# A change to a kernel

A Trainium2 kernel in raw Bass. Each change is traced through the code before it is run; then its result is given, and at the end why.

## The inputs

From the reference program:

~~~python
kernel_name = 'mk_seq_preln_d1_jaxref_r4_4f9719'
~~~

The reference program's inputs, by name, type and shape:

~~~text
L0_attn_x: float32 [8, 512, 256]
L0_attn_Wq: float32 [256, 256]
L0_attn_bq: float32 [256]
L0_attn_Wk: float32 [256, 256]
L0_attn_bk: float32 [256]
L0_attn_Wv: float32 [256, 256]
L0_attn_bv: float32 [256]
L0_attn_Wo: float32 [256, 256]
L0_attn_bo: float32 [256]
L0_ffn_gate_w: float32 [16, 256]
L0_ffn_Wg: float32 [16, 1024, 256]
L0_ffn_Wu: float32 [16, 1024, 256]
L0_ffn_Wd: float32 [16, 256, 1024]
L0_ffn_Sg: float32 [512, 256]
L0_ffn_Su: float32 [512, 256]
L0_ffn_Sd: float32 [256, 512]
~~~

## The kernel

This version passes the check below. Parts that the changes do not touch are left out, as marked.

~~~python
from contextlib import ExitStack
import numpy as np
import concourse.bass as bass
from concourse import mybir
F32 = mybir.dt.float32
F32R = mybir.dt.float32r
BF16 = mybir.dt.bfloat16
I32 = mybir.dt.int32
U32 = mybir.dt.uint32
ALU = mybir.AluOpType
ACT = mybir.ActivationFunctionType
AX = mybir.AxisListType.X
P = 128
B, S, D = 8, 512, 256
T = B * S
NH, DH = 16, 16
WIN = 64
KD = D // P
NT = S // P
E, I, IS = 16, 1024, 512
CAP = T * 2 // E
BITS = 30
PER = BITS // (B - 2)
CT = CAP // P
KI, KS_ = I // P, IS // P
EPS = 1e-5
SCALE = DH ** -0.5
NEG = -1e30
HQ = 4
# ... lines 30 to 36 stand in the diff
LO = [0] + [P * i - WIN for i in range(1, NT)]
HI = [S] + [min(P * i + P + WIN, S) for i in range(1, NT)]
W = [h - l for l, h in zip(LO, HI)]
WZ = [w + 2 for w in W]
SIDE = ZC + 1
FAR = [0, WIN + SIDE, WIN, WIN]
UPPER = [0, SIDE, SIDE, ZC]
def three(h_l, h_r, l_l, l_r):
    return ((h_l, h_r), (h_l, l_r), (l_l, h_r))
def is_peeled(step, n):
    return isinstance(step, int) and step < n
def wait_alone(eng, tally, sem, value):
    eng.wait_ge(sem, value)
    eng.sem_inc(tally[eng.engine], 1)
def build(nc, d):
    with ExitStack() as ctx:
        def sem(name):
# ... lines 54 to 60 stand in the diff
        d["ht"] = scratch("h_t", (B, P, KD, S))
        ident = ctx.enter_context(nc.sbuf_tensor("ident", [P, P], F32))
        bias = ctx.enter_context(nc.sbuf_tensor("bias_qk", [P, 2, KD], F32))
        eps = ctx.enter_context(nc.sbuf_tensor("eps", [P, 1], F32))
# ... lines 65 to 72 stand in the diff
        project(nc, d, sem, tally, ident, bias, eps, ks, qs, v, mask, ident16)
        attend(nc, d, sem, tally, ks, qs, v, mask, ident16)
        att.close()
        mlp(nc, d, sem, tally, ident, eps)
def mlp(nc, d, sem, tally, ident, eps):
    TT = T // P
    with ExitStack() as ctx:
        def sb(name, shape, dt=F32):
            return ctx.enter_context(nc.sbuf_tensor(name, shape, dt))
        group = sb("group", [P, TT, E, CT], BF16)
        wparts = sb("wparts", [P, TT, E, 3], BF16)
        pm = sb("pm", [P, TT, E], BF16)
        probs = sb("probs", [P, NT, B, E])
        seg = sb("seg_probs", [P, S])
        cur = sb("cur", [P, 1], I32)
        blk = sb("blk", [P, P])
        before = sb("before", [P, P])
        lists = ExpertLists(nc, ctx, sem, pm, group, wparts)
        with ExitStack() as early:
            ht_b = early.enter_context(nc.sbuf_tensor("ht_b", [P, 3, 2, KD, S], F32R))
        weights = ExpertWeights(nc, ctx, sem)
# ... lines 94 to 96 left out
def project(nc, d, sem, tally, ident, bias, eps, ks, qs, vs, mask, ident16):
    with ExitStack() as ctx:
        def sb(name, shape, dt=F32):
            return ctx.enter_context(nc.sbuf_tensor(name, shape, dt))
        w32 = sb("wqkv", [P, 3, KD, D])
        w_hi = sb("wqkv_hi", [P, 3, KD, D], F32R)
        w_lo = sb("wqkv_lo", [P, 3, KD, D], F32R)
        bv = sb("bv", [P, D])
        x = sb("x", [P, 2, NT, D])
        xn = sb("xn", [P, 2, NT, D])
# ... lines 107 to 112 left out
        qk = sb("qk", [P, 2, 4, KD, NT, ZC], F32R)
        m32 = sb("mask32", [P, S + WZ[1]])
        ps_t = ctx.enter_context(nc.psum_tensor("ps_t", [P, KD, S], F32))
        ps_qk = ctx.enter_context(nc.psum_tensor("ps_qk", [P, 4, S], F32))
        ps_v = ctx.enter_context(nc.psum_tensor("ps_v", [P, 2, 2, D], F32))
        w_in = sem("p_w_in")
        i_in = sem("p_i_in")
        m_in = sem("p_m_in")
        x_in = [sem("p_x_in0"), sem("p_x_in1")]
        whi = sem("p_whi")
        ready = sem("p_ready")
# ... lines 124 to 133 left out
        qhi_s = sem("p_qhi")
        qlo_s = sem("p_qlo")
        z_s = sem("p_z")
        v_s = sem("p_v")
        vev_s = sem("p_vev")
        out_s = [sem("p_out0"), sem("p_out1")]
        with nc.Block() as block:
            @block.sync
            def _(sp):
                sp.dma_start(x[:, 0], d["x"][0]).then_inc(x_in[0], 16)
                sp.dma_start(ident[:], d["ident"]).then_inc(i_in, 16)
                for n, w in enumerate(("Wq", "Wk", "Wv")):
                    sp.dma_start(w32[:, n], d[w]).then_inc(w_in, 16)
                sp.dma_start(bias[:, 0], d["bq"]).then_inc(w_in, 16)
                sp.dma_start(bias[:, 1], d["bk"]).then_inc(w_in, 16)
                sp.dma_start(bv[:], d["bv"]).then_inc(w_in, 16)
                sp.dma_start(x[:, 1], d["x"][1]).then_inc(x_in[1], 16)
                sp.dma_start(m32[:], d["mask"]).then_inc(m_in, 16)
                def step(i, h, more):
                    b = i * 2 + h
                    if more:
# ... lines 155 to 182 stand in the diff
                    pool.tensor_copy(rows[:, :, :, P], rows[:, :, 0, 0:1].to_broadcast([P, 4 * KD, NT])).then_inc(z_s, 1)
            @block.scalar
            def _(act):
                act.wait_ge(ready, 1)
                def std_of(b):
                    act.wait_ge(mv_s, b * NT + NT)
                    act.activation(std[:], mv[:, :, 1], ACT.Sqrt, bias=eps[:, 0:1]).then_inc(std_s, 1)
                def hi_parts(b, h):
                    act.wait_ge(tr_s, b + 1)
                    act.activation(xt_hi[:, h], ps_t[:], ACT.Copy).then_inc(thi_s, 1)
                def qk_hi(b, h, first):
# ... lines 194 to 200 stand in the diff
                std_of(0)
                act.wait_ge(w_in, 16 * 6)
                act.activation(w_hi[:], w32[:], ACT.Copy).then_inc(whi, 1)
                hi_parts(0, 0)
                def step(b, h, first, more):
                    if more:
                        std_of(b + 1)
                    qk_hi(b, h, first)
                    if more:
                        hi_parts(b + 1, 1 - h)
                step(0, 0, True, True)
                step(1, 1, True, True)
                with act.Fori(1, B // 2 - 1) as i:
                    step(i * 2, 0, False, True)
                    step(i * 2 + 1, 1, False, True)
                step(B - 2, 0, False, True)
                step(B - 1, 1, False, False)
            @block.vector
            def _(dve):
                def norm(i, h, b, first):
                    dve.wait_ge(x_in[h], i * 16 + 16)
# ... lines 222 to 231 left out
                    for t in range(NT):
                        last = dve.tensor_scalar(xn[:, h, t], x[:, h, t], mv[:, t, 0:1], rstd[:, t:t + 1],
                                                 ALU.subtract, ALU.mult)
# ... lines 235 to 239 left out
                def qk_lo(b, h):
                    for n in range(4):
                        w, m = n // 2, n % 2
                        dve.wait_ge(qhi_s, b * 4 + (n + 1))
                        dve.scalar_tensor_tensor(out=qk[:, h, 2 * w + 1, m, :, 0:P], in0=ps_qk[:, n].rearrange("p (k i) -> p k i", i=P),
                                                 scalar=bias[:, w, m:m + 1], in1=qk[:, h, 2 * w, m, :, 0:P].bitcast(F32),
                                                 op0=ALU.add, op1=ALU.subtract).then_inc(qlo_s, 1)
                def v_out(b):
                    for n in range(2):
                        dve.wait_ge(v_s, b * 2 + (n + 1))
                        dve.tensor_tensor(vs[:, bass.ds(b * NT + 2 * n, 2), :], ps_v[:, n],
                                          bv[:].unsqueeze(1).to_broadcast([P, 2, D]), ALU.add).then_inc(vev_s, 1)
# ... lines 252 to 269 left out
            def _(pe):
# ... lines 271 to 278 left out
                def q_and_k(b, h, first):
                    pe.wait_ge(tlo_s, b + 1)
                    for n in range(4):
# ... lines 282 to 284 left out
                        ms = slice(m * P, (m + 1) * P)
# ... lines 286 to 291 left out
                def v(b, h, first):
                    for n in range(2):
                        if not first:
                            pe.wait_ge(vev_s, b * 2 + (n - 1))
                        for j in range(2):
                            t = 2 * n + j
                            ts = slice(t * P, (t + 1) * P)
                            k_n = 0
                            for k in range(KD):
                                for l, r in three(xt_hi[:, h, k, ts], w_hi[:, 2, k], xt_lo[:, h, k, ts], w_lo[:, 2, k]):
                                    last = pe.matmul(ps_v[:, n, j], l, r, start=k_n == 0, stop=k_n == 3 * KD - 1)
                                    k_n += 1
                        last.then_inc(v_s, 1)
                pe.wait_ge(i_in, 16)
                transposes(0, 0, True)
                pe.wait_ge(wlo, 1)
                def step(b, h, first, more):
                    q_and_k(b, h, first)
                    if more:
                        transposes(b + 1, 1 - h, False)
                    v(b, h, first)
                step(0, 0, True, True)
                step(1, 1, False, True)
                with pe.Fori(1, B // 2 - 1) as i:
                    step(i * 2, 0, False, True)
                    step(i * 2 + 1, 1, False, True)
                step(B - 2, 0, False, True)
                step(B - 1, 1, False, False)
def attend(nc, d, sem, tally, ks, qs, vs, mask, ident16):
    with ExitStack() as ctx:
# ... lines 322 to 329 stand in the diff
        on = sb("on", [P, 2, S])
        DC = NH * S // P
        den = sb("den", [P, DC])
        ps_s = ctx.enter_context(nc.psum_tensor("ps_s", [P, RING, S], F32))
        ps_p = ctx.enter_context(nc.psum_tensor("ps_p", [P, 2, 2, S], F32))
        ps_o = ctx.enter_context(nc.psum_tensor("ps_o", [P, S], F32))
        qk_in = [sem(f"a_qk_in{s}") for s in range(UB)]
        ones_s = sem("a_ones")
        v_s = sem("a_v")
        m_in = [sem(f"a_m_in{s}") for s in range(UB)]
        sc_s = sem("a_sc")
        mx_s = sem("a_mx")
        neg_s = sem("a_neg")
        mt_s = sem("a_mt")
        st_s = sem("a_st")
# ... lines 345 to 350 stand in the diff
        rden_s = sem("a_rden")
        rden_out = sem("a_rden_out")
        SCORES = [(j, h) for j in range(NT) for h in range(HQ)]
        TJOBS = [(i, p) for i in range(NT) for p in range(HQ // 2)]
# ... lines 355 to 361 stand in the diff
            return tile[:, ZC * n - WIN - 1:ZC * n - WIN - 1 + WZ[n]]
        def tile_of(tile, n):
            return tile[:, ZC * n:ZC * n + P]
        with nc.Block() as block:
            @block.gpsimd
            def _(pool):
                def near_only(u, i):
                    pool.wait_ge(exp_s, u * SJ + 2 * (i + 1))
                    for n in range(W[i] // WIN):
                        first, sign = (n * (WIN + 1), 1) if n < 2 else (UPPER[i] + (n - 2) * (WIN + 1), -1)
                        part = pt[i][:, u % 2, :, first:first + WIN]
                        last = pool.affine_select(out=part, in_=part, pattern=[[0, HQ], [sign, WIN]], compare_op=ALU.is_ge,
                                                  fill=0.0, base=sign * (n % 2) * WIN, channel_multiplier=-sign)
                    last.then_inc(sel_s, 1)
                def take_v(u):
                    b, t = u // UB, u % UB
                    if u >= 2:
                        pool.wait_ge(av_s, u - 1)
                    src = vs[:, b * NT:(b + 1) * NT, t * HQ * DH:(t + 1) * HQ * DH].rearrange("p n (h c) -> p n h c", c=DH)
                    dst = vx[:, u % 2].rearrange("p n (h c) -> p n h c", c=VW)[:, :, :, 0:DH]
                    pool.tensor_copy(dst, src).then_inc(v_s, 1)
                pool.memset(vx[:], 1.0).then_inc(ones_s, 1)
                pool.wait_ge(ones_s, 1)
                for u in range(NU):
                    take_v(u)
                    for i in range(1, NT):
                        near_only(u, i)
            @block.sync
# ... lines 390 to 413 stand in the diff
                def load_den(b):
                    for s in range(2):
                        sp.wait_ge(out_s[s], 16 * (UB // 2) * (b + 1))
                    src = d["ot"][b].rearrange("t (h r) (c i) -> t h r c i", r=32, i=DC)[:, :, DH]
                    sp.dma_start(den[:], src).then_inc(den_in, 16)
                def store_rden(b):
                    sp.wait_ge(rden_s, b + 1)
                    sp.dma_start(d["rden"][b].rearrange("h (c i) -> (h c) i", i=DC), den[:]).then_inc(rden_out, 16)
                    sp.wait_ge(rden_out, b * 16 + 16)
                for u in range(UB):
                    load(u)
                m_rows(0)
                for u in range(NU):
                    b, t = u // UB, u % UB
                    if u + 1 < NU:
                        m_rows(u + 1)
                    if u + UB < NU:
                        sp.wait_ge(st_s, (u + 1) * SJ)
                        load(u + UB)
                    if u >= 1:
                        store(u - 1)
                    if b >= 1 and t == 1:
                        load_den(b - 1)
                    if b >= 1 and t == 3:
                        store_rden(b - 1)
                store(NU - 1)
                for h in range(2):
                    sp.wait_ge(out_s[h], 16 * NU // 2)
            @block.vector
            def _(dve):
                def maxima(u):
                    if u >= 2:
                        dve.wait_ge(neg_s, 2 * (u - 1))
                    for g, (j, h) in enumerate(SCORES):
# ... lines 448 to 464 stand in the diff
                for u in range(NU):
                    maxima(u)
                    if u >= 9 and u % UB == 1:
                        reciprocals((u - 9) // UB)
                reciprocals(B - 2)
            @block.scalar
            def _(act):
                def out_rows(u):
                    act.wait_ge(av_s, u + 1)
# ... lines 474 to 479 stand in the diff
                        if n == 0 and u >= 2:
                            act.wait_ge(av_s, u - 1)
                        dst, src = pt[i][:, u % 2, 2 * p:2 * p + 2], ps_p[:, n % 2]
                        if i in (1, 2):
                            dst = dst.rearrange("p r (s c) -> p r s c", s=2)[:, :, :, 0:ZC]
                            src = src[:, :, 0:2 * ZC].rearrange("p r (s c) -> p r s c", s=2)
                        elif i == NT - 1:
                            dst, src = dst[:, :, 0:WZ[i]], src[:, :, 0:WZ[i]]
# ... lines 488 to 493 stand in the diff
            def _(pe):
                def score(u, g):
                    b, t = u // UB, u % UB
                    j, h = SCORES[g]
                    n = u * SG + g
                    if g == 0:
# ... lines 500 to 508 stand in the diff
                    pe.matmul(out, q, k, start=True, stop=True).then_inc(sc_s, 1)
                def exponents(u, n):
# ... lines 511 to 517 stand in the diff
                        for r in range(2):
# ... lines 519 to 527 stand in the diff
                        else:
                            last = pe.matmul(out[:, 0:WZ[i]], k, window(q, i), start=True, stop=True)
                    last.then_inc(st_s, 1)
                def near(rows, v, p, i):
                    out = ps_o[rows, LO[i]:HI[i]]
                    if i < NT - 1:
                        pe.matmul(out.rearrange("p (k c) -> p k c", c=WIN), v,
                                  p.rearrange("p (k c) -> p k c", c=WIN + 1)[:, :, 0:WIN],
                                  start=False, stop=True, skip_group_check=True)
                    else:
                        pe.matmul(out[:, 0:WIN], v, p[:, 0:WIN], start=False, stop=True, skip_group_check=True)
                        pe.matmul(out[:, WIN:W[i]], v, p[:, WIN + 1:W[i] + 1], start=False, stop=True, skip_group_check=True)
                def times_v(u, i):
                    s = u % 2
                    if i == 0:
                        pe.wait_ge(exp_s, (u + 1) * SJ)
                        pe.wait_ge(v_s, u + 1)
                        if u >= 1:
                            pe.wait_ge(nrm_s, u)
                    else:
                        pe.wait_ge(sel_s, u * (NT - 1) + i)
                    for h in range(HQ):
                        rows, v = slice(32 * h, 32 * h + 32), vx[:, s, i, h * VW:(h + 1) * VW]
                        if i == 0:
                            pe.matmul(ps_o[rows, 0:N0], v, pt[0][:, s, h, 0:N0], start=True, stop=True, skip_group_check=True)
                        else:
                            near(rows, v, pt[i][:, s, h], i)
                    for h in range(HQ):
                        rows, v = slice(32 * h, 32 * h + 32), vx[:, s, i, h * VW:(h + 1) * VW]
                        if i == 0:
                            last = pe.matmul(ps_o[rows, N0:S], v[0:1], pt[0][0:1, s, h, N0:S], start=False, stop=True,
                                             skip_group_check=True)
                        else:
                            z = FAR[i]
                            last = pe.matmul(ps_o[rows, 0:1], v, pt[i][:, s, h, z:z + 1], start=False, stop=True,
# ... lines 563 to 569 left out
                for u in range(NU):
                    for n in range(SJ):
                        if u + 2 < NU:
# ... lines 573 to 577 left out
                for i in range(NT):
                    times_v(NU - 1, i)
def front(nc, d, sem, tally, ident, eps, group, wparts, pm, probs, seg_probs, cur, blk, before, lists, weights, ht_b):
    SWC = 2 * KD * IS + KS_ * D
# ... lines 582 to 584 left out
    wo32 = weights.w32[:, SWC:SWC + KD * D].rearrange("p (k n) -> p k n", k=KD)
    ga32 = weights.w32[:, SWC + KD * D:SWC + KD * (D + E)].rearrange("p (k n) -> p k n", k=KD)
    DC = NH * S // P
    with ExitStack() as ctx:
        def sb(name, shape, dt=F32):
            return ctx.enter_context(nc.sbuf_tensor(name, shape, dt))
        x1 = sb("x1", [P, T // P, D])
# ... lines 592 to 613 left out
        wo_hi = sb("wo_hi", [P, KD, D], F32R)
        wo_lo = sb("wo_lo", [P, KD, D], F32R)
        ga_hi = sb("ga_hi", [P, KD, E], F32R)
        ga_lo = sb("ga_lo", [P, KD, E], F32R)
        bo = sb("bo", [P, D])
# ... lines 619 to 623 left out
        with ExitStack() as late:
            def sl(name, shape):
                return late.enter_context(nc.sbuf_tensor(name, shape, F32))
            past = sl("past", [P, CT, T // P * E])
# ... lines 628 to 631 left out
            slot1 = sl("slot1", [P, T // P * E])
            jt = sl("jt", [P, T // P * E])
        ot = sb("ot", [P, 2, KD, S])
        rd = sb("rd", [P, KD, S])
        hn = sb("hn", [P, 2, NT, D])
        ot_hi = sb("ot_hi", [P, KD, S], F32R)
        ot_lo = sb("ot_lo", [P, KD, S], F32R)
        ps_gu = ctx.enter_context(nc.psum_tensor("ps_gu", [P, 2, S], F32))
        ps_y = ctx.enter_context(nc.psum_tensor("ps_y", [P, S], F32))
        ps_t = ctx.enter_context(nc.psum_tensor("ps_t3", [P, KD, S], F32))
        ps_w0 = ctx.enter_context(nc.psum_tensor("ps_w", [P, 2, D], F32))
        ps_n = ctx.enter_context(nc.psum_tensor("ps_n", [P, S], F32))
        ps_c = ctx.enter_context(nc.psum_tensor("ps_c", [P, S], F32))
        ps_w = [ps_w0[:], ps_c[:].rearrange("p (j n) -> p j n", j=2)]
        ps_g = ps_n[:, 64:64 + NT * E].rearrange("p (t e) -> p t e", t=NT)
        LIST = slice(16, 16 + lists.COLS)
# ... lines 648 to 684 left out
        out_s = [sem("s_out0"), sem("s_out1")]
# ... lines 686 to 700 left out
        def ht(b, part):
            return ht_b[:, b - 3, part] if 3 <= b < 6 else ht_a[:, b % 3, part]
# ... lines 703 to 705 left out
        def down(w, k):
            o = 2 * KD * IS + k * D
            return w[:, o:o + D]
        def y_bank(b, t):
            return ps_t[:, 0, 0:D] if b >= 2 and t % 2 else ps_y[:, 0:D]
        with nc.Block() as block:
            @block.sync
            def _(sp):
                def load_ot(b):
                    if b >= 2:
                        sp.wait_ge(otlo_s, b - 1)
                    for k in range(KD):
                        for u in range(UB // KD):
                            src = d["ot"][b, k * (UB // KD) + u].rearrange("(h r) q -> h r q", r=32)[:, 0:DH]
                            sp.dma_start(ot[u * HQ * DH:(u + 1) * HQ * DH, b % 2, k], src).then_inc(ot_in[b % 2], 16)
                def load_rd(b):
                    if b >= 1:
                        sp.wait_ge(on_s, b)
                    for k in range(KD):
                        sp.dma_start(rd[:, k], d["rden"][b, k * (NH // KD):(k + 1) * (NH // KD), :].unsqueeze(1)
                                     .to_broadcast([NH // KD, DH, S])).then_inc(rd_in, 16)
# ... lines 727 to 736 left out
                den_rows = d["ot"][B - 1].rearrange("t (h r) (c i) -> t h r c i", r=32, i=DC)[:, :, DH]
# ... lines 738 to 758 left out
                def store(b):
                    sp.wait_ge(yev_s, b * NT + NT)
                    sp.dma_start(d["out"].rearrange("(b t p) n -> b p t n", t=NT, p=P)[b],
                                 x1[:, b * NT:(b + 1) * NT]).then_inc(out_s[b % 2], 16)
# ... lines 763 to 769 left out
                for h in range(2):
                    sp.wait_ge(out_s[h], 16 * (B // 2))
            @block.gpsimd
            def _(pool):
                def parts(b):
                    pool.wait_ge(othi_s, b + 1)
                    pool.tensor_tensor(ot_lo[:], ot[:, b % 2], ot_hi[:].bitcast(F32), ALU.subtract).then_inc(otlo_s, 1)
                def biased(b):
                    pool.wait_ge(x_in[b], 16)
                    xs = x1[:, b * NT:(b + 1) * NT]
                    pool.tensor_tensor(xs, xs, bo[:].unsqueeze(1).to_broadcast([P, NT, D]), ALU.add).then_inc(xb_s, 1)
# ... lines 781 to 786 left out
                for dst, src in ((wo32, "Wo"), (ga32, "gate"), (bo[:], "bo")):
                    pool.dma_start(dst, d[src]).then_inc(w_in, 16)
                for dst, src in ((sw32, "Sw"), (blk[:], "blk"), (before[:], "before")):
                    pool.dma_start(dst, d[src]).then_inc(sw_in, 16)
                pool.wait_ge(w_in, 48)
                parts(0)
                biased(0)
                parts(1)
# ... lines 795 to 797 left out
                parts(2)
                biased(2)
                biased(3)
                parts(3)
                low(0)
                low(1)
                parts(4)
# ... lines 805 to 807 left out
                parts(5)
# ... lines 809 to 811 left out
                parts(6)
                biased(7)
                low(5)
                parts(7)
# ... lines 816 to 835 left out
            def _(act):
                def ot_part(b):
# ... lines 838 to 840 left out
                    act.activation(ot_hi[:], ot[:, b % 2], ACT.Copy).then_inc(othi_s, 1)
# ... lines 842 to 844 left out
                def ht_part(b):
# ... lines 846 to 851 left out
                    act.activation(ht(b, 0), ps_t[:], ACT.Copy).then_inc(hthi_s, 1)
# ... lines 853 to 857 left out
                def high(g):
# ... lines 859 to 861 left out
                    act.activation(h_hi[:, g % HC], h32[:, g % 2], ACT.Copy).then_inc(hhi_s, 1)
                act.wait_ge(w_in, 48)
                act.activation(wo_hi[:], wo32, ACT.Copy).then_inc(whi, 1)
                act.activation(ga_hi[:], ga32, ACT.Copy).then_inc(whi, 1)
# ... lines 866 to 868 left out
                act.activation(sw_hi[:], sw32, ACT.Copy).then_inc(swhi, 1)
# ... lines 870 to 919 left out
            def _(dve):
                def divide(b):
                    dve.wait_ge(ot_in[b % 2], (b // 2 + 1) * 64)
                    dve.wait_ge(rd_in, (b + 1) * 32)
                    dve.tensor_tensor(ot[:, b % 2], ot[:, b % 2], rd[:], ALU.mult).then_inc(on_s, 1)
# ... lines 925 to 930 left out
                def norm(b):
# ... lines 932 to 944 left out
                    for t in range(NT):
                        last = dve.tensor_scalar(hn[:, b % 2, t], x1[:, b * NT + t, :], mv[:, t, 0:1], rstd[:, t:t + 1],
                                                 ALU.subtract, ALU.mult)
# ... lines 948 to 954 left out
                def h_of(g):
# ... lines 956 to 959 left out
                    dve.tensor_tensor(h32[:, g % 2], ge[:, g % 2], ps_gu[:, 1], ALU.mult).then_inc(h_s, 1)
# ... lines 961 to 970 left out
                def soften():
# ... lines 972 to 974 left out
                    dve.tensor_tensor(gl[:].rearrange(flat), logits[:].rearrange(flat),
                                      gmax[:].unsqueeze(2).to_broadcast(wide), ALU.subtract).then_inc(soft_s, 1)
                def share():
# ... lines 978 to 982 left out
                    dve.tensor_tensor(probs[:].rearrange(flat), gl[:].rearrange(flat),
                                      gr[:].unsqueeze(2).to_broadcast(wide), ALU.mult).then_inc(soft_s, 1)
# ... lines 985 to 1000 left out
                def update(n):
                    dve.wait_ge(tot_s, n + 1)
                    dve.tensor_scalar(hit[:], ps_c[:, 0:1], float(CAP), bits_f[:, n:n + 1], ALU.is_ge,
                                      ALU.mult).then_inc(hit_s, 1)
# ... lines 1005 to 1028 left out
                def choose_equal():
                    dve.wait_ge(seg_n_s, 2)
                    done(dve.tensor_scalar(need[:], ps_n[:, 0:1], -1.0, float(CAP), ALU.mult, ALU.add))
                    done(dve.tensor_scalar(need[:], need[:], ps_n[:, 1:2], None, ALU.subtract))
                    done(dve.scalar_tensor_tensor(out=equal[:], in0=run[:], scalar=need[:, 0:1], in1=equal[:],
                                                  op0=ALU.is_le, op1=ALU.mult))
# ... lines 1035 to 1039 left out
                def number_all():
                    dve.wait_ge(seg_n_s, 3)
                    done(dve.scalar_tensor_tensor(out=run[:], in0=run[:], scalar=ps_n[:, 2:3], in1=above[:],
                                                  op0=ALU.add, op1=ALU.mult))
# ... lines 1044 to 1053 left out
                def slot_row():
                    done(dve.tensor_scalar(past[:, 0], jt[:], -float(P), -1.0, ALU.mult, ALU.add))
                    done(dve.tensor_tensor(pm[:].rearrange("p t e -> p (t e)"), slot1[:], past[:, 0], ALU.add))
                def slot_group():
                    spread = [P, T // P * E, CT]
                    done(dve.tensor_tensor(group[:].rearrange("p t e g -> p (t e) g"), jt[:].unsqueeze(2).to_broadcast(spread),
                                           lists.iota32[:, 0:CT].unsqueeze(1).to_broadcast(spread), ALU.is_equal))
# ... lines 1061 to 1179 left out
            def _(pe):
                def wo(b):
                    pe.wait_ge(otlo_s, b + 1)
                    for n in range(2):
                        if b >= 1:
                            pe.wait_ge(x1_s, b * 2 + (n - 1))
                        for j in range(2):
                            ts = slice((2 * n + j) * P, (2 * n + j + 1) * P)
# ... lines 1188 to 1201 left out
                def route(b):
# ... lines 1203 to 1205 left out
                    for t in range(NT):
                        ts = slice(t * P, (t + 1) * P)
# ... lines 1208 to 1236 left out
                def down_tile(b, t):
# ... lines 1238 to 1241 left out
                    ts = slice(t * P, (t + 1) * P)
# ... lines 1243 to 1374 left out
class ExpertLists:
# ... lines 1376 to 1378 left out
    TILES = T // P
    def __init__(self, nc, stack, sem, pm, group, wparts):
        def sb(name, shape, dt=F32):
            return stack.enter_context(nc.sbuf_tensor(name, shape, dt))
# ... lines 1383 to 1393 left out
        self.xg = sb("xg", [P, CT, D])
# ... lines 1395 to 1404 left out
    def make_rhs(self, dve, e):
        for g in range(CT):
            sel = self.group[:, :, e, g].unsqueeze(2)
            dve.tensor_tensor(self.rhs[:, :, g, 0:2], self.ids[:], sel.to_broadcast([P, self.TILES, 2]), ALU.mult)
            last = dve.tensor_tensor(self.rhs[:, :, g, 2:5], self.wparts[:, :, e, :],
                                     sel.to_broadcast([P, self.TILES, 3]), ALU.mult)
        last.then_inc(self.rhs_s, 1)
    def make_hot(self, dve, e, c):
        n = self.TILES // self.PARTS
        ts = slice(c * n, (c + 1) * n)
        dve.tensor_tensor(self.hot[:, ts], self.pm[:, ts, e:e + 1].to_broadcast([P, n, P]),
                          self.iota[:].unsqueeze(1).to_broadcast([P, n, P]), ALU.is_equal).then_inc(self.hot_s, 1)
# ... lines 1417 to 1423 left out
    def take(self, dve, e, s, bank):
# ... lines 1425 to 1427 left out
        dve.scalar_tensor_tensor(out=self.idx[:, s], in0=self.lst[:, :, 0], scalar=float(P), in1=self.lst[:, :, 1],
                                 op0=ALU.mult, op1=ALU.add).then_inc(self.idx_s, 1)
# ... lines 1430 to 1432 left out
    def gather(self, pool, tally, rows, e, s, tiles=range(CT)):
        wait_alone(pool, tally, self.idx_s, e + 1)
        for c in tiles:
            pool.indirect_dma_start(self.xg[:, c], None, rows, bass.IndirectOffsetOnAxis(ap=self.idx[:, s, c:c + 1], axis=0)
                                    ).then_inc(self.xg_in, 16)
class ExpertWeights:
    COLS = 3 * KD * I
    STEP = COLS // KI
    def __init__(self, nc, stack, sem):
        self.w32 = stack.enter_context(nc.sbuf_tensor("w32", [P, self.COLS], F32))
# ... lines 1443 to 1445 left out
    def place_parts(self, nc, stack):
        self.hi = stack.enter_context(nc.sbuf_tensor("w_hi", [P, 2, self.COLS], F32R))
        self.lo = stack.enter_context(nc.sbuf_tensor("w_lo", [P, 2, self.COLS], F32R))
    def load(self, sp, d, e, n):
        cs = slice(n * KD * I, (n + 1) * KD * I)
        sp.dma_start(self.w32[:, cs], d["We"][e, :, cs]).then_inc(self.in_s[n], 16)
    def hi_part(self, act, e, s, m):
        for n in range(m * self.STEP // (KD * I), (m * self.STEP + self.STEP - 1) // (KD * I) + 1):
            act.wait_ge(self.in_s[n], e * 16 + 16)
        cs = slice(m * self.STEP, (m + 1) * self.STEP)
        act.activation(self.hi[:, s, cs], self.w32[:, cs], ACT.Copy).then_inc(self.hi_s, 1)
    def lo_part(self, eng, e, s, m):
        eng.wait_ge(self.hi_s, e * KI + (m + 1))
        cs = slice(m * self.STEP, (m + 1) * self.STEP)
        eng.tensor_tensor(self.lo[:, s, cs], self.w32[:, cs], self.hi[:, s, cs].bitcast(F32),
                          ALU.subtract).then_inc(self.lo_s, 1)
def experts(nc, d, sem, tally, ident, lists, weights):
    w_hi, w_lo, wlo_s = weights.hi, weights.lo, weights.lo_s
    with ExitStack() as ctx:
        def sb(name, shape, dt=F32):
            return ctx.enter_context(nc.sbuf_tensor(name, shape, dt))
# ... lines 1467 to 1469 left out
        def down(w, s, k):
            o = 2 * KD * I + k * D
            return w[:, s, o:o + D]
# ... lines 1473 to 1481 left out
        ys = sb("ys", [P, 2, CT, D])
        ps_gu = ctx.enter_context(nc.psum_tensor("ps_gu6", [P, 2, 2, CAP], F32))
        ps_y = ctx.enter_context(nc.psum_tensor("ps_y6", [P, 2, S], F32))
        ps_t = ctx.enter_context(nc.psum_tensor("ps_t6", [P, KD, CAP], F32))
# ... lines 1486 to 1498 left out
        with nc.Block() as block:
# ... lines 1500 to 1524 left out
            def _(act):
                def x_hi(e):
                    act.wait_ge(tr_s, e + 1)
                    for k in range(KD):
                        act.activation(xt_hi[:, k], ps_t[:, k], ACT.Copy).then_inc(xhi_s, 1)
# ... lines 1530 to 1532 left out
                for e in range(E):
                    s, more = e % 2, e + 1 < E
                    for m in range(KI):
# ... lines 1536 to 1544 left out
                        act.activation(h_hi[:, m], h32[:, (e * KI + m) % HB], ACT.Copy).then_inc(hhi_s, 1)
# ... lines 1546 to 1548 left out
                    for c in range(CT):
# ... lines 1550 to 1554 left out
                        act.activation(ys[:, s, c], ps_y[:, c % 2, 0:D], ACT.Copy,
                                       scale=wt[:, e % SLOTS, c:c + 1]).then_inc(ys_s, 1)
            @block.vector
            def _(dve):
# ... lines 1559 to 1573 left out
                for e in range(E):
                    s, more = e % 2, e + 1 < E
                    for m in range(KI):
# ... lines 1577 to 1579 left out
                        dve.tensor_tensor(h32[:, (e * KI + m) % HB], ge[:, m % 2], ps_gu[:, m % 2, 1], ALU.mult).then_inc(h_s, 1)
# ... lines 1581 to 1592 left out
            def _(pe):
# ... lines 1594 to 1600 left out
                for e in range(E):
# ... lines 1602 to 1620 left out
                    def contract(t, ks):
                        ts = slice(t * P, (t + 1) * P)
                        for k in ks:
# ... lines 1624 to 1626 left out
                            for l, r in three(h_hi[:, k, ts], down(w_hi, s, k), h_lo[:, k, ts], down(w_lo, s, k)):
                                last = pe.matmul(ps_y[:, t % 2, 0:D], l, r, start=c == 0, stop=c == 3 * KI - 1)
# ... lines 1629 to 1633 left out
                    contract(1, range(KI - 1))
                    contract(0, range(KI - 1, KI)).then_inc(y_s, 1)
                    contract(1, range(KI - 1, KI)).then_inc(y_s, 1)
                    for t in range(2, CT):
                        pe.wait_ge(ys_s, e * CT + (t - 1))
                        contract(t, range(KI)).then_inc(y_s, 1)
_OUT = ((B, S, D), "float32")
def _mask():
    p = np.arange(P)[:, None]
    c = np.arange(S)[None]
    near = np.abs(p - c) <= WIN
    first = np.where(near | (p == 0) | (c == 0), 0.0, NEG)
    z = np.arange(WZ[1])[None]
    far = z % ZC == WIN
    c = z - (z > WIN) - (z > WIN + ZC)
    rest = np.where(far | ((c >= p) & (c <= p + 2 * WIN)), 0.0, NEG)
    return np.concatenate([first, rest], 1).astype(np.float32)
def _layouts(a):
    def rows(w):
        return np.ascontiguousarray(w.reshape(-1, P, w.shape[-1]).transpose(1, 0, 2))
    def rows_e(w):
# ... lines 1655 to 1664 stand in the diff
    out["Sw"] = np.concatenate([rows(g[n].T).reshape(P, -1) for n in ("Sg", "Su", "Sd")], 1)
    out["We"] = np.concatenate([rows_e(g[n].transpose(0, 2, 1)).reshape(E, P, -1) for n in ("Wg", "Wu", "Wd")], 2)
    out["mask"] = _mask()
    out["ident"] = np.eye(P, dtype=np.float32)
    p = np.arange(P)
    same = p[:, None] % E == p[None] % E
    out["blk"] = same.astype(np.float32)
    out["before"] = (same & (p[:, None] < p[None])).astype(np.float32)
    bits = [2.0 ** (BITS - 1 - n) for n in range(BITS)] + [0.0]
    out["bits"] = np.ascontiguousarray(np.broadcast_to(np.array(bits, np.float32), (P, len(bits))))
    out["iota"] = np.ascontiguousarray(np.broadcast_to(p.astype(np.float32), (P, P)))
    tiles = np.arange(T // P).reshape(B, NT).T.reshape(-1)
    ids = np.stack(np.broadcast_arrays(tiles[None], p[:, None]), -1)
    out["ids"] = np.ascontiguousarray(ids.astype(np.float32))
    return out
def program(nc, arrays):
    d = {}
    for name, a in arrays.items():
        d[name] = nc.dram_tensor(f"in_{name}", a.shape, F32, kind="ExternalInput").ap()
    d["out"] = nc.dram_tensor("out", (T, D), F32, kind="ExternalOutput").ap()
    build(nc, d)
def kernel(**inputs):
# ... lines 1687 to 1692 left out
    return r.results[0]["out"].reshape(B, S, D)
~~~

## The check

Each version is built for the chip and then run in the instruction-level simulator with its race detector on. The run must end, and the outputs must be finite and agree with the reference within bounds. A version can fail by a data race, a semaphore race, a deadlock, NaN or inf, wrong values, a read of memory that it has not written, or a refusal by the build. The simulator fills memory that was never written with NaN and refuses most reads of bytes that still belong to an earlier tile. The race detector takes semaphore waits and drains, with what follows from them, as order. Queue order serves between TensorE's matmuls and transposes, except in the row-tile case below; on another engine it does not order a compute instruction's write after an earlier compute instruction's read, whatever the distance. It also counts as data races, when nothing orders them, two engines on one PSUM bank and 32-partition quadrant, reads included; two matmuls from different row tiles of one tiling mode into one bank and quadrant; and two Pool instructions in which different Q7 cores both read or both write the same 16 partitions, the cores being counted from each operand's start partition. A wait on an engine's compute instruction covers its earlier compute instructions. Most reads of SBUF or PSUM bytes last written under another tensor's name are refused, padding included.

## Change 1, to the kernel above

~~~diff
--- before.py
+++ after.py
@@ -30,7 +30,7 @@
 UB = NH // HQ
 NU = B * UB
 VW = 32
-M_ROW = 48
+M_ROW = 96
 RING = 3
 ZC = P + 1
 ZS = NT * ZC
@@ -54,7 +54,7 @@
             return ctx.enter_context(nc.semaphore(name))
         def scratch(name, shape):
             return nc.dram_tensor(name, shape, F32).ap()
-        d["qk"] = scratch("qk_parts", (B, 4, D, ZS))
+        d["qk"] = scratch("qk_parts", (B, UB, 4, DH, HQ, ZS))
         d["ot"] = scratch("attn_t", (B, UB, P, S))
         d["rden"] = scratch("rden", (B, NH, S))
         d["hn"] = scratch("h_rows", (T, D))
@@ -65,8 +65,8 @@
         tally = {nc.vector.engine: sem("tally_dve"), nc.gpsimd.engine: sem("tally_pool"),
                  nc.sync.engine: sem("tally_sp")}
         att = ctx.enter_context(ExitStack())
-        ks = att.enter_context(nc.sbuf_tensor("ks", [P, UB, HQ // 2, ZS], F32R))
-        qs = att.enter_context(nc.sbuf_tensor("qs", [P, UB, HQ // 2, ZS], F32R))
+        ks = att.enter_context(nc.sbuf_tensor("ks", [P, UB, HQ, ZS], F32R))
+        qs = att.enter_context(nc.sbuf_tensor("qs", [P, UB, HQ, ZS], F32R))
         v = att.enter_context(nc.sbuf_tensor("v", [P, B * NT, D], F32))
         mask = att.enter_context(nc.sbuf_tensor("mask16", [P, S + WZ[1]], BF16))
         ident16 = att.enter_context(nc.sbuf_tensor("ident16", [P, P], BF16))
@@ -155,28 +155,32 @@
                         sp.wait_ge(xn_s, b + 1)
                         sp.dma_start(x[:, h], d["x"][b + 2]).then_inc(x_in[h], 16)
                     sp.wait_ge(z_s, b + 1)
-                    sp.dma_start(d["qk"][b].rearrange("c (m p) q -> p c m q", p=P),
-                                 qk[:, h].rearrange("p c m k i -> p c m (k i)").bitcast(F32)).then_inc(out_s[h], 16)
+                    for c in range(4):
+                        for m in range(KD):
+                            dst = d["qk"][b, m * UB // KD:(m + 1) * UB // KD, c].rearrange("t d h q -> t (d h) q")
+                            sp.dma_start(dst, qk[:, h, c, m].rearrange("p k i -> p (k i)").bitcast(F32)).then_inc(out_s[h], 16)
                 with sp.Fori(0, B // 2 - 1) as i:
                     step(i, 0, True)
                     step(i, 1, True)
                 step(B // 2 - 1, 0, False)
                 step(B // 2 - 1, 1, False)
                 for h in range(2):
-                    sp.wait_ge(out_s[h], 16 * (B // 2))
+                    sp.wait_ge(out_s[h], 128 * (B // 2))
             @block.gpsimd
             def _(pool):
                 pool.memset(eps[:], EPS).then_inc(ready, 1)
                 pool.wait_ge(ready, 1)
                 pool.memset(qs[:].bitcast(F32), 0.0).then_inc(ready, 1)
                 pool.wait_ge(ready, 2)
-                pool.memset(ks[:].bitcast(F32), 1.0).then_inc(ready, 1)
+                pool.memset(ks[:].bitcast(F32), 0.0).then_inc(ready, 1)
                 pool.wait_ge(ready, 3)
+                pool.memset(ks[M_ROW:M_ROW + 2].bitcast(F32), 1.0).then_inc(ready, 1)
+                pool.wait_ge(ready, 4)
                 pool.wait_ge(m_in, 16)
                 pool.tensor_copy(mask[:], m32[:]).then_inc(ready, 1)
                 pool.wait_ge(i_in, 16)
                 pool.tensor_copy(ident16[:], ident[:]).then_inc(ready, 1)
-                pool.wait_ge(ready, 5)
+                pool.wait_ge(ready, 6)
                 for b in range(B):
                     pool.wait_ge(qlo_s, b * 4 + 4)
                     rows = qk[:, b % 2].rearrange("p c m k i -> p (c m) k i")
@@ -194,7 +198,7 @@
                     for n in range(4):
                         act.wait_ge(qk_s, b * 4 + (n + 1))
                         if n == 0 and not first:
-                            act.wait_ge(out_s[h], b * 8 - 8 * h)
+                            act.wait_ge(out_s[h], (b * 8 - 8 * h) * 8)
                         w, m = n // 2, n % 2
                         act.activation(qk[:, h, 2 * w, m, :, 0:P], ps_qk[:, n].rearrange("p (k i) -> p k i", i=P), ACT.Identity,
                                        bias=bias[:, w, m:m + 1]).then_inc(qhi_s, 1)
@@ -322,8 +326,8 @@
         def sb(name, shape, dt=F32):
             return ctx.enter_context(nc.sbuf_tensor(name, shape, dt))
         vx = sb("vx", [P, 2, NT, HQ * VW])
-        mx = sb("mx", [P, 2, 2, 2, NT])
-        nm = sb("nm", [P, 2, 2, 2 * NT], F32R)
+        mx = sb("mx", [P, 2, HQ, NT])
+        nm = sb("nm", [P, 2, HQ * NT], F32R)
         mt = sb("mt", [P, 2, 32])
         junk = sb("junk_s", [P, RING, S], BF16)
         pt = [sb(f"pt{i}", [P, 2, HQ, S if i == 0 else 2 * SIDE]) for i in range(NT)]
@@ -345,6 +349,7 @@
         exp_s = sem("a_exp")
         av_s = sem("a_av")
         sel_s = sem("a_sel")
+        far_s = sem("a_far")
         nrm_s = sem("a_nrm")
         out_s = [sem("a_out0"), sem("a_out1")]
         den_in = sem("a_den_in")
@@ -355,7 +360,7 @@
         SG, SJ = len(SCORES), len(TJOBS)
         N0 = P + WIN
         MK = P // 32
-        LOADS, MROWS = 12, 2 * MK + 4
+        LOADS, MROWS = 4, MK
         def whole(tile):
             return tile.rearrange("p (k c) -> p k c", c=ZC)[:, :, 0:P]
         def window(tile, n):
@@ -390,24 +395,15 @@
             def _(sp):
                 def load(u):
                     b, t = u // UB, u % UB
-                    for dst, parts in ((qs, (0, 0, 1)), (ks, (2, 3, 2))):
-                        for n, part in enumerate(parts):
-                            heads = d["qk"][b, part, t * HQ * DH:(t + 1) * HQ * DH, :].rearrange(
-                                "(p r c) q -> r c p q", r=2, c=DH)
-                            for r in range(2):
-                                row = 64 * r + DH * n
-                                sp.dma_start(dst[row:row + DH, t].bitcast(F32), heads[r]).then_inc(qk_in[t], 16)
+                    for dst, row, part, n in ((qs, 0, 0, 1), (qs, DH, 0, 2), (ks, 0, 2, 2), (ks, 2 * DH, 2, 1)):
+                        sp.dma_start(dst[row:row + n * DH, t].bitcast(F32),
+                                     d["qk"][b, t, part:part + n].rearrange("c d h q -> (c d) h q")).then_inc(qk_in[t], 16)
                 def m_rows(u):
                     t = u % UB
                     sp.wait_ge(mt_s, u + 1)
-                    for r in range(2):
-                        rows = qs[64 * r + M_ROW:64 * r + M_ROW + 2, t].bitcast(F32)
-                        for k in range(MK):
-                            dst = rows.rearrange("c p (j i) -> c (p j) i", j=NT)[:, :, 32 * k:32 * k + 32]
-                            sp.dma_start(dst, mt[32 * k + 16 * r:32 * k + 16 * r + 16, u % 2]).then_inc(m_in[t], 16)
-                        for z in (1, 2):
-                            sp.dma_start(rows[:, :, ZC * z + P:ZC * (z + 1)], mt[16 * r:16 * r + 16:NT, u % 2, 0:1],
-                                         allow_slow_non_contiguous=True).then_inc(m_in[t], 16)
+                    rows = qs[M_ROW:M_ROW + 2, t].bitcast(F32).rearrange("c h (j i) -> c (h j) i", j=NT)
+                    for k in range(MK):
+                        sp.dma_start(rows[:, :, 32 * k:32 * k + 32], mt[32 * k:32 * k + 32, u % 2]).then_inc(m_in[t], 16)
                 def store(u):
                     sp.wait_ge(nrm_s, u + 1)
                     sp.dma_start(d["ot"][u // UB, u % UB], on[:, u % 2]).then_inc(out_s[u % 2], 16)
@@ -448,17 +444,17 @@
                         dve.wait_ge(sc_s, u * SG + g + 1)
                         n, m = (S, mask[:, 0:S]) if j == 0 else (WZ[j], mask[:, S:S + WZ[j]])
                         dve.tensor_tensor_reduce(junk[:, (u * SG + g) % RING, 0:n], ps_s[:, (u * SG + g) % RING, 0:n], m, 1.0, -3e38, ALU.add, ALU.max,
-                                                 mx[:, u % 2, h % 2, h // 2, j:j + 1]).then_inc(mx_s, 1)
+                                                 mx[:, u % 2, h, j:j + 1]).then_inc(mx_s, 1)
                     dve.wait_ge(mx_s, (u + 1) * SG)
-                    m = mx[:, u % 2].rearrange("p r h j -> p r (h j)")
-                    dve.tensor_scalar(nm[:, :, 0], m, -1.0, None, ALU.mult).then_inc(neg_s, 1)
+                    m = mx[:, u % 2].rearrange("p h j -> p (h j)")
+                    dve.tensor_scalar(nm[:, 0], m, -1.0, None, ALU.mult).then_inc(neg_s, 1)
                     dve.wait_ge(neg_s, 2 * u + 1)
-                    dve.scalar_tensor_tensor(out=nm[:, :, 1], in0=m, scalar=-1.0, in1=nm[:, :, 0].bitcast(F32),
+                    dve.scalar_tensor_tensor(out=nm[:, 1], in0=m, scalar=-1.0, in1=nm[:, 0].bitcast(F32),
                                              op0=ALU.mult, op1=ALU.subtract).then_inc(neg_s, 1)
                     dve.wait_ge(neg_s, 2 * u + 2)
                     if u >= 2:
                         dve.wait_ge(m_in[(u - 2) % UB], ((u - 2) // UB + 1) * 16 * MROWS)
-                    dve.transpose(mt[:, u % 2], nm[:].rearrange("p r c m -> p (r c m)").bitcast(F32)).then_inc(mt_s, 1)
+                    dve.transpose(mt[:, u % 2], nm[:].rearrange("p c m -> p (c m)").bitcast(F32)).then_inc(mt_s, 1)
                 def reciprocals(b):
                     dve.wait_ge(den_in, b * 16 + 16)
                     dve.reciprocal(den[:], den[:]).then_inc(rden_s, 1)
@@ -474,6 +470,13 @@
                     if u >= 2:
                         act.wait_ge(out_s[u % 2], 16 * (u // 2))
                     act.activation(on[:, u % 2], ps_o[:], ACT.Copy).then_inc(nrm_s, 1)
+                def far_rows(u):
+                    t = u % UB
+                    act.wait_ge(m_in[t], (u // UB + 1) * 16 * MROWS)
+                    rows = qs[M_ROW:M_ROW + 2, t]
+                    act.activation(rows.rearrange("c h (j i) -> c h j i", j=NT)[:, :, 1:3, P],
+                                   rows[:, :, 0:1].bitcast(F32).to_broadcast([2, HQ, 2]), ACT.Copy).then_inc(far_s, 1)
+                far_rows(0)
                 for u in range(NU):
                     for n, (i, p) in enumerate(TJOBS):
                         act.wait_ge(st_s, u * SJ + n + 1)
@@ -488,6 +491,8 @@
                         act.activation(dst, src, ACT.Exp, scale=SCALE).then_inc(exp_s, 1)
                         if n == 0 and u >= 2:
                             out_rows(u - 2)
+                        if n == 5 and u + 1 < NU:
+                            far_rows(u + 1)
                 out_rows(NU - 2)
                 out_rows(NU - 1)
             @block.tensor
@@ -500,9 +505,8 @@
                         pe.wait_ge(qk_in[t], (b + 1) * 16 * LOADS)
                     if n >= RING:
                         pe.wait_ge(mx_s, n + 1 - RING)
-                    rows = slice(64 * (h % 2), 64 * (h % 2) + M_ROW)
-                    q = tile_of(qs[rows, t, h // 2], j)
-                    k = ks[rows, t, h // 2]
+                    q = tile_of(qs[0:M_ROW, t, h], j)
+                    k = ks[0:M_ROW, t, h]
                     k = whole(k) if j == 0 else window(k, j)
                     out = ps_s[:, n % RING]
                     out = out.rearrange("p (k c) -> p k c", c=P) if j == 0 else out[:, 0:WZ[j]]
@@ -511,7 +515,7 @@
                     b, t = u // UB, u % UB
                     i, p = TJOBS[n]
                     if n == 0:
-                        pe.wait_ge(m_in[t], (b + 1) * 16 * MROWS)
+                        pe.wait_ge(far_s, u + 1)
                     if u * SJ + n >= 2:
                         pe.wait_ge(exp_s, u * SJ + n - 1)
                     if i == 0:
@@ -519,9 +523,8 @@
                             pe.matmul(ps_p[:, n % 2, r, 0:N0], ident16[:], mask[:, 0:N0], start=True, stop=False,
                                       skip_group_check=True)
                     for r in range(2):
-                        rows = slice(64 * r, 64 * r + 64)
-                        k = tile_of(ks[rows, t, p], i)
-                        q, out = qs[rows, t, p], ps_p[:, n % 2, r]
+                        k = tile_of(ks[:, t, 2 * p + r], i)
+                        q, out = qs[:, t, 2 * p + r], ps_p[:, n % 2, r]
                         if i == 0:
                             last = pe.matmul(out.rearrange("p (k c) -> p k c", c=P), k, whole(q), start=False,
                                              stop=True, skip_group_check=True)
@@ -1655,10 +1658,14 @@
         return np.ascontiguousarray(w.reshape(w.shape[0], -1, P, w.shape[-1]).transpose(0, 2, 1, 3))
     g = {k.split("_", 2)[-1]: np.asarray(v) for k, v in a.items()}
     out = {"x": np.ascontiguousarray(g["x"].reshape(B, NT, P, D).transpose(0, 2, 1, 3))}
-    for n in ("Wq", "Wk", "Wv", "Wo"):
+    def by_step(w):
+        return np.ascontiguousarray(w.reshape(-1, UB, HQ, DH).transpose(0, 1, 3, 2).reshape(w.shape))
+    for n in ("Wv", "Wo"):
         out[n] = rows(g[n])
+    for n in ("Wq", "Wk"):
+        out[n] = rows(by_step(g[n]))
     for n in ("bq", "bk"):
-        out[n] = np.ascontiguousarray(g[n].reshape(KD, P).T)
+        out[n] = np.ascontiguousarray(by_step(g[n]).reshape(KD, P).T)
     for n in ("bv", "bo"):
         out[n] = np.ascontiguousarray(np.broadcast_to(g[n], (P, D)))
     out["gate"] = rows(g["gate_w"].T)
~~~

### Trace

1. The hunks in order.
- `M_ROW` goes from 48 to 96.
- `d["qk"]` becomes `(B, UB, 4, DH, HQ, ZS)`.
- `ks`, `qs` become `[P, UB, HQ, ZS]`, one head per slot.
- The qk store becomes 8 DMAs per batch, and the final `out_s` wait becomes `128 * (B // 2)`.
- Pool fills `ks` with 0, then rows 96:98 with 1. The `ready` counts shift by one.
- The `qk_hi` wait on `out_s[h]` is multiplied by 8.
- `mx`, `nm` are reshaped. `far_s` is new. `LOADS, MROWS = 4, MK`.
- `load` has 4 DMAs and `m_rows` has 4. The far-column DMAs are removed.
- The DVE indices of `mx`, `nm` change.
- ScalarE gets `far_rows`, called first and at `n == 5`.
- `score` uses rows 0:96. `exponents` waits on `far_s` and uses all 128 rows.
- On the host, `by_step` permutes the columns of Wq, Wk, bq, bk.

2. Constants: UB = 4, NU = 32, ZC = 129, ZS = 516, SG = 16, SJ = 8, MK = 4, WZ = [514, 258, 258, 194].

3. Space. `ks` and `qs` each take 4·4·516·4 = 33024 B, up 33024 B together. In `attend`:
- ks and qs 66048, v 32768, mask 1540, ident16 256, ident 512
- vx 4096, junk 3072, pt0 16384, pt1..3 3·8320 = 24960, on 4096, den 256

The sum is about 154 KB, well inside the roughly 208 KiB usable. In `project` the printed tensors add 18432 + 1024 + 8192 + 8192 + 33024 + 3080 to about 101 KB, giving about 173 KB. Lines 107 to 112 are left out, so that total cannot be closed.

4. Does the store agree with the permutation? `by_step` puts new column t·64 + d·4 + h in place of the old t·64 + h·16 + d. Partition p of chunk m is column 128m + p, so t = 2m + p//64, d = (p%64)//4, h = p%4. The destination slice is `m * UB // KD:(m + 1) * UB // KD`, which is 0:2 and then 2:4, viewed as `t (d h) q`, shape [2, 64, 516]. That matches the source [128, 516] in element order. For `bq` of shape (256,), `reshape(-1, UB, HQ, DH)` gives (1, 4, 4, 16), and the same permutation applies. The layouts agree.

5. Store counts. Each batch adds 8·16 = 128 to `out_s[h]`.
- b = 2, h = 0 waits (16 − 0)·8 = 128, batch 0.
- b = 3, h = 1 waits (24 − 8)·8 = 128, batch 1.
- b = 7 waits (56 − 8)·8 = 384, batches 1, 3, 5.

Can a later batch's increments fill the count? Its stores follow `z_s`, which follows `qlo_s`, which follows this same wait, so none are in flight. The final wait of 512 is four batches per slot.

6. Pool fills. Each memset is followed by its wait, at 1, 2, 3, 4. The two copies bring the count to 6, and the wait is 6. `ks[96:98]` starts at partition 96, a quadrant start, and `wait_ge(ready, 3)` orders it after the zero fill. ScalarE's `ready >= 1` still means `eps`.

7. Operand rows. The parts are 0 = q hi, 1 = q lo, 2 = k hi, 3 = k lo.
- `qs` rows 0:16 hold q hi, rows 16:48 hold q hi and q lo.
- `ks` rows 0:32 hold k hi and k lo, rows 32:48 hold k hi.

The products are hi·hi, hi·lo, lo·hi. The merge `(c d)` is legal, since the stride of c is DH times the stride of d. Rows 48:96 are zero in both tensors. Rows 96:98 of `ks` are 1, and rows 98:128 are zero in both. `score` stops at row 96 and so excludes the maxima. All matmuls start at row 0, so the old split across row tiles is gone. `qk_in[t]` gains 64 per load, equal to `16 * LOADS`.

8. The maxima path. `nm` flattens to 32 columns, ordered c·16 + h·4 + j. After the 32×32 block transpose, `mt[32k + col, i]` holds query 32k + i. The destination `c (h j) i` is [2, 16, 129], and the merge holds because 516 = 4·129. The slice 32k:32k+32 gives 2·16 rows of 32, matching the 32 source partitions in c, h, j order. Columns 0:128 of each tile are written and column 128 is not. `m_in[t]` gains 64 per unit, as both waits on it expect.

9. `far_rows`. It reads column 0 of each head in rows 96:98, which is query 0 of tile 0. It writes column P of tiles 1 and 2, at offsets 257 and 386. The removed DMA took `mt[16r:16r+16:NT, ., 0:1]`, which is j = 0 and query 0, so the value is the same. `window(q, n)` spans 64:322, 193:451 and 322:516.
- For i = 1, `FAR` = 64 + 130 = 194 maps to source column 129 + 64 = 193, absolute 257.
- For i = 2, source column 64 is absolute 257.
- For i = 3, source column 64 is absolute 386.

The used columns are therefore exactly the written ones. Shapes are [2, 4, 2] on both sides, the start partition is 96, and the tensor is in SBUF. The read is of bytes landed under `m_in[t]`. The destination is F32R, so the copy rounds. The hi row is already rounded. The lo row is a residual that the matmul reads as F32R in any case.

10. Are the writes to `qs` rows 96:98 ordered after earlier reads? Slot t was last read by `exponents(u − 4)`. Before `far_rows(u)` at `n == 5` of unit u − 1, ScalarE has waited `st_s >= (u − 1)·8 + 6`, which covers every exponent matmul of u − 4. For u = 4 that is 30 against the 8 needed. `m_rows(u)` is issued in trip u − 1, after the SP wait `st_s >= (u − 1)·8` in trip u − 2. At the end, `m_rows(31)` follows trip 27's wait `st_s >= 224`, which covers unit 27, the slot's previous user. ScalarE's read in `far_rows(u − 4)` precedes `far_s`, then `exponents(u − 4)`, then that same `st_s` wait, so the new DMA cannot overtake it.

11. The removed PE wait on `m_in[t]`. It is replaced by `far_s >= u + 1`, and the instruction that raises `far_s` follows ScalarE's wait on `m_in[t]`, so the order carries through. `far_s` has one producer and reaches 32. `load(u + 4)` writes rows 0:48 after `st_s >= (u + 1)·8`, which follows both the scores and the exponents of u. Rows 96:98 are disjoint from the rows `score` reads.

12. Can ScalarE block at `far_rows(u + 1)`? It needs `m_rows(u + 1)`, which SP issues at the top of trip u. That needs `mt_s >= u + 2` and trip u − 1 finished. Trip u − 1 waits `st_s >= 8u` and, in `store(u − 2)`, `nrm_s >= u − 1`. ScalarE raises that at `n == 0` of unit u, before `n == 5`. `maxima(u + 1)` needs the scores of u + 1, while the printed loop head `if u + 2 < NU` guards work two units ahead. Lines 563 to 569 and 573 to 577 are left out. In the den chain, `store_rden(0)` at trip 7 needs `reciprocals(0)` after `maxima(9)`. ScalarE is by then past `far_rows(8)`, because `m_rows(8)` comes before it in trip 7. PE stalls only at `exponents(9, 0)`, and the scores of unit 9 come earlier in its queue. No cycle shows in the printed lines.

13. Weighing. The counts, layouts and orders all close, and no certain fault appears. The riskiest new access is ScalarE's write to `qs[96:98]` in `far_rows`. It is closed by `act.wait_ge(st_s, u * SJ + n + 1)` against earlier matmuls and by `pe.wait_ge(far_s, u + 1)` against later ones. Residual risk lies in the `project` space total and in how the builder treats the new DMA patterns. The forecast is a pass.

Verdict before the run: it passes the check (chance of passing: 77 in 100).

### Result

The version passed the check. It also gave the right result on a Trainium2 chip.

## Why change 1 passed

A near version failed with a data race:

~~~text
RaceCondition: Serialization hazard (Pool instruction with Q7 core 0 reading SBUF partitions 96-111 then Pool instruction with Q7 core 6 reading SBUF partitions 96-111): the earlier instruction is Pool instruction #20 and engine Pool is only synchronized with Pool instructions through #19 when the current instruction issues; two Q7 cores both reading, or both writing, the same 16 SBUF partitions at the same time can corrupt data and hang the Pool engine (seen on trn2 hardware). Make the Pool engine wait for the earlier instruction's completion before it issues the current one.
Earlier instruction:
[cut]
~~~

From that version to this one:

~~~diff
--- before.py
+++ after.py
@@ -386,20 +386,10 @@
                     dst = vx[:, u % 2].rearrange("p n (h c) -> p n h c", c=VW)[:, :, :, 0:DH]
                     pool.tensor_copy(dst, src).then_inc(v_s, 1)
-                def far_rows(u):
-                    t = u % UB
-                    pool.wait_ge(m_in[t], (u // UB + 1) * 16 * MROWS)
-                    rows = qs[M_ROW:M_ROW + 2, t]
-                    pool.tensor_copy(rows.rearrange("c h (j i) -> c h j i", j=NT)[:, :, 1:3, P],
-                                     rows[:, :, 0:1].to_broadcast([2, HQ, 2])).then_inc(far_s, 1)
                 pool.memset(vx[:], 1.0).then_inc(ones_s, 1)
                 pool.wait_ge(ones_s, 1)
-                far_rows(0)
                 for u in range(NU):
                     take_v(u)
-                    near_only(u, 1)
-                    if u + 1 < NU:
-                        far_rows(u + 1)
-                    near_only(u, 2)
-                    near_only(u, 3)
+                    for i in range(1, NT):
+                        near_only(u, i)
             @block.sync
             def _(sp):
@@ -481,4 +471,11 @@
                         act.wait_ge(out_s[u % 2], 16 * (u // 2))
                     act.activation(on[:, u % 2], ps_o[:], ACT.Copy).then_inc(nrm_s, 1)
+                def far_rows(u):
+                    t = u % UB
+                    act.wait_ge(m_in[t], (u // UB + 1) * 16 * MROWS)
+                    rows = qs[M_ROW:M_ROW + 2, t]
+                    act.activation(rows.rearrange("c h (j i) -> c h j i", j=NT)[:, :, 1:3, P],
+                                   rows[:, :, 0:1].bitcast(F32).to_broadcast([2, HQ, 2]), ACT.Copy).then_inc(far_s, 1)
+                far_rows(0)
                 for u in range(NU):
                     for n, (i, p) in enumerate(TJOBS):
@@ -495,4 +492,6 @@
                         if n == 0 and u >= 2:
                             out_rows(u - 2)
+                        if n == 5 and u + 1 < NU:
+                            far_rows(u + 1)
                 out_rows(NU - 2)
                 out_rows(NU - 1)
~~~

The fragile place is `far_rows`, whose operand `qs[M_ROW:M_ROW + 2, t]` starts at partition 96. In the near version it is a `pool.tensor_copy`. Q7 cores are counted from the operand's start partition, so core 0 reads partitions 96-111. `take_v` and `near_only` start at partition 0, so core 6 reads that range.

The message gives the rule: two Q7 cores must not both read, or both write, the same 16 partitions without a wait between them. The Trainium skill, "GPSIMD Engine Reference", states that consecutive Pool instructions are no barrier between cores. The pair is likely `far_rows(0)` then `take_v(0)`, whose only wait stands under `if u >= 2`. Nothing on Pool waits on `far_s`. On a chip the near version was not run.

This version makes the copy an `act.activation`, and every Pool operand in `attend` starts at partition 0. `act.wait_ge(m_in[t], ...)` orders the copy after the DMA, `act.wait_ge(st_s, u * SJ + n + 1)` after earlier matmuls on the slot, and `pe.wait_ge(far_s, u + 1)` holds later ones.

One Pool instruction at partition 96 remains, `pool.memset(ks[M_ROW:M_ROW + 2].bitcast(F32), 1.0)`. `pool.wait_ge(ready, 3)` parts it from the zero fill of `ks`, and `pool.wait_ge(ready, 4)` from the copy into `mask`.

The trace in hindsight. Steps 9 to 11 decided it, by closing the columns and the orders around `far_rows`.

Step 6 listed the waits at 3 and 4 but tested the memset at partition 96 only for its quadrant start and for write order. It never counted Q7 cores, which is the hazard those waits also close. No step asked what putting `far_rows` on ScalarE avoids.

Step 12 rested on the left-out PE loop body for where the scores of unit 9 are issued, and step 3 could not close the `project` total. Step 9 assumed how a copy into F32R rounds. The result settles these: the tensors fit, the build takes the new DMA patterns, the run ends, and the values agree, on the chip too.

To carry over. When a change adds a Pool compute instruction whose operand starts at a partition other than 0, count the Q7 cores from that start and check for a wait on completion between it and each Pool neighbour that reads, or writes, the same 16 partitions. When the work moves to another engine, retrace its waits against the DMA that fills the rows and the matmuls that read them.
